# Map stage: PSUM bank rotation and waits of the window matmuls, order of the window, spread, hidden and output work on TensorE and ScalarE, and the hold ahead of the transposes

A Trainium2 kernel in raw Bass, reviewed for correctness before it was run.

## The reference

~~~python
import numpy as np
import jax
import jax.numpy as jnp
def _softmax(x, axis=-1):
    return jax.nn.softmax(x, axis=axis)
def _gelu(x):
    return jax.nn.gelu(x, approximate=True)
def _silu(x):
    return jax.nn.silu(x)
def _sigmoid(x):
    return jax.nn.sigmoid(x)
def _layernorm(x, axis=-1, eps=1e-5):
    m = jnp.mean(x, axis=axis, keepdims=True)
    v = jnp.var(x, axis=axis, keepdims=True)
    return (x - m) / jnp.sqrt(v + eps)
def _scatter_add(tgt, idx, src, axis=0):
    return tgt.at[idx].add(src)
def _segment_sum(src, seg, n):
    return jax.ops.segment_sum(src, seg, n)
kernel_name = 'mk_metaformer_d1_conv_nchw96_f94f06'
def setup_inputs(seed: int = 0):
    np.random.seed(seed)
    _w = jnp.asarray
    def _rec_inputs():
        import jax
        import jax.numpy as jnp
        _gk = jax.random.key(seed)
        x = -0.0004039 + 1 * jax.random.normal(jax.random.fold_in(_gk, 1), (2, 96, 256, 256), jnp.float32)
        return x
    x = _rec_inputs()
    def _L0_conv_setup():
        import jax, jax.numpy as jnp
        import numpy as np
        from functools import partial
        EPS = 1e-05
        def _positions(size, step, ps):
            pos = []
            for i in range(0, size + step - ps, step):
                t = i
                if i + ps > size:
                    t = size - ps
                pos.append(t)
            return np.asarray(pos, dtype=np.int32)
        def _div_factor(size, step, ps):
            f = np.ones(size, dtype=np.float32)
            for i in range(step, size + step - ps, step):
                top, down = (i, i + ps - step)
                if top + ps > size:
                    top = size - ps
                f[top:down] *= 0.5
            return f
        def _layernorm(x, w, b):
            m = jnp.mean(x, axis=-1, keepdims=True)
            v = jnp.var(x, axis=-1, keepdims=True)
            return (x - m) / jnp.sqrt(v + EPS) * w + b
        def _gelu(x):
            return jax.nn.gelu(x, approximate=False)
        HEADS = 4
        key = jax.random.key(seed)
        ks = jax.random.split(key, 8)
        dim, qk_dim, mlp_dim = (96, 64, 192)
        b, h, w = (2, 256, 256)
        s = lambda fan: 1.0 / np.sqrt(fan)
        return {'x': jax.random.normal(ks[0], (b, dim, h, w), jnp.float32), 'norm1_w': jnp.ones((dim,), jnp.float32), 'norm1_b': jnp.zeros((dim,), jnp.float32), 'wq': jax.random.normal(ks[1], (dim, qk_dim), jnp.float32) * s(dim), 'wk': jax.random.normal(ks[2], (dim, qk_dim), jnp.float32) * s(dim), 'wv': jax.random.normal(ks[3], (dim, dim), jnp.float32) * s(dim), 'wproj': jax.random.normal(ks[4], (dim, dim), jnp.float32) * s(dim), 'norm2_w': jnp.ones((dim,), jnp.float32), 'norm2_b': jnp.zeros((dim,), jnp.float32), 'fc1_w': jax.random.normal(ks[5], (dim, mlp_dim), jnp.float32) * s(dim), 'fc1_b': jnp.zeros((mlp_dim,), jnp.float32), 'dw_w': jax.random.normal(ks[6], (mlp_dim, 1, 5, 5), jnp.float32) * s(25), 'dw_b': jnp.zeros((mlp_dim,), jnp.float32), 'fc2_w': jax.random.normal(ks[7], (mlp_dim, dim), jnp.float32) * s(mlp_dim), 'fc2_b': jnp.zeros((dim,), jnp.float32), 'ps': 16}
    _L0_conv_all = _L0_conv_setup()
    _L0_conv_in = {k: v for k, v in _L0_conv_all.items() if k in ('norm1_w', 'norm1_b', 'wq', 'wk', 'wv', 'wproj', 'norm2_w', 'norm2_b', 'fc1_w', 'fc1_b', 'dw_w', 'dw_b', 'fc2_w', 'fc2_b', )}
    del _L0_conv_all
    def _L0_ffn_setup():
        import jax, jax.numpy as jnp
        import numpy as np
        def _float_quantize(x, exp_bits, man_bits):
            bias = 2 ** (exp_bits - 1) - 1
            _, e = jnp.frexp(x)
            e = e - 1
            e = jnp.maximum(e, 1 - bias)
            scale = jnp.exp2((e - man_bits).astype(x.dtype))
            q = jnp.round(x / scale) * scale
            max_val = jnp.asarray((2.0 - 2.0 ** (-man_bits)) * 2.0 ** bias, x.dtype)
            q = jnp.where(jnp.abs(q) > max_val, jnp.sign(q) * jnp.inf, q)
            return jnp.where(x == 0, jnp.zeros_like(x), q)
        EXP_MUL, MAN_MUL = (5, 2)
        EXP_ACC, MAN_ACC = (5, 10)
        q_mul = lambda x: _float_quantize(x, EXP_MUL, MAN_MUL)
        q_acc = lambda x: _float_quantize(x, EXP_ACC, MAN_ACC)
        def _qlinear(x, W, b):
            y = q_acc(jnp.einsum('bsk,nk->bsn', q_mul(x), q_mul(W)))
            return q_acc(y + q_mul(b))
        key = jax.random.key(seed)
        ks = jax.random.split(key, 5)
        n_embd, hidden = (96, 4 * 96)
        B, S = (16, 4096)
        s_in = 1.0 / np.sqrt(n_embd)
        s_h = 1.0 / np.sqrt(hidden)
        return {'x': jax.random.normal(ks[0], (B, S, n_embd), jnp.float32), 'W1': jax.random.normal(ks[1], (hidden, n_embd), jnp.float32) * s_in, 'b1': jax.random.normal(ks[2], (hidden,), jnp.float32) * s_in, 'W2': jax.random.normal(ks[3], (n_embd, hidden), jnp.float32) * s_h, 'b2': jax.random.normal(ks[4], (n_embd,), jnp.float32) * s_h}
    _L0_ffn_all = _L0_ffn_setup()
    _L0_ffn_in = {k: v for k, v in _L0_ffn_all.items() if k in ('W1', 'b1', 'W2', 'b2', )}
    del _L0_ffn_all
    return {
        "x": x,
        "L0_conv_norm1_w": _L0_conv_in["norm1_w"],
        "L0_conv_norm1_b": _L0_conv_in["norm1_b"],
        "L0_conv_wq": _L0_conv_in["wq"],
        "L0_conv_wk": _L0_conv_in["wk"],
        "L0_conv_wv": _L0_conv_in["wv"],
        "L0_conv_wproj": _L0_conv_in["wproj"],
        "L0_conv_norm2_w": _L0_conv_in["norm2_w"],
        "L0_conv_norm2_b": _L0_conv_in["norm2_b"],
        "L0_conv_fc1_w": _L0_conv_in["fc1_w"],
        "L0_conv_fc1_b": _L0_conv_in["fc1_b"],
        "L0_conv_dw_w": _L0_conv_in["dw_w"],
        "L0_conv_dw_b": _L0_conv_in["dw_b"],
        "L0_conv_fc2_w": _L0_conv_in["fc2_w"],
        "L0_conv_fc2_b": _L0_conv_in["fc2_b"],
        "L0_ffn_W1": _L0_ffn_in["W1"],
        "L0_ffn_b1": _L0_ffn_in["b1"],
        "L0_ffn_W2": _L0_ffn_in["W2"],
        "L0_ffn_b2": _L0_ffn_in["b2"],
    }
def reference(x, L0_conv_norm1_w, L0_conv_norm1_b, L0_conv_wq, L0_conv_wk, L0_conv_wv, L0_conv_wproj, L0_conv_norm2_w, L0_conv_norm2_b, L0_conv_fc1_w, L0_conv_fc1_b, L0_conv_dw_w, L0_conv_dw_b, L0_conv_fc2_w, L0_conv_fc2_b, L0_ffn_W1, L0_ffn_b1, L0_ffn_W2, L0_ffn_b2):
    import jax
    import jax.numpy as jnp
    def _L0_conv_ref(x, norm1_w, norm1_b, wq, wk, wv, wproj, norm2_w, norm2_b, fc1_w, fc1_b, dw_w, dw_b, fc2_w, fc2_b, ps):
        import jax, jax.numpy as jnp
        import numpy as np
        from functools import partial
        EPS = 1e-05
        def _positions(size, step, ps):
            pos = []
            for i in range(0, size + step - ps, step):
                t = i
                if i + ps > size:
                    t = size - ps
                pos.append(t)
            return np.asarray(pos, dtype=np.int32)
        def _div_factor(size, step, ps):
            f = np.ones(size, dtype=np.float32)
            for i in range(step, size + step - ps, step):
                top, down = (i, i + ps - step)
                if top + ps > size:
                    top = size - ps
                f[top:down] *= 0.5
            return f
        def _layernorm(x, w, b):
            m = jnp.mean(x, axis=-1, keepdims=True)
            v = jnp.var(x, axis=-1, keepdims=True)
            return (x - m) / jnp.sqrt(v + EPS) * w + b
        def _gelu(x):
            return jax.nn.gelu(x, approximate=False)
        HEADS = 4
        b, c, h, w = x.shape
        step = ps - 2
        if h == ps and w == ps:
            step = ps
        tops = _positions(h, step, ps)
        lefts = _positions(w, step, ps)
        nh, nw = (len(tops), len(lefts))
        n = nh * nw
        row_idx = tops[:, None] + np.arange(ps)
        col_idx = lefts[:, None] + np.arange(ps)
        crop = x[:, :, row_idx[:, None, :, None], col_idx[None, :, None, :]]
        tok = crop.transpose(0, 2, 3, 4, 5, 1).reshape(b * n, ps * ps, c)
        y = _layernorm(tok, norm1_w, norm1_b)
        qk_dim = wq.shape[1]
        hd_q = qk_dim // HEADS
        hd_v = c // HEADS
        q = (y @ wq).reshape(b * n, ps * ps, HEADS, hd_q).transpose(0, 2, 1, 3)
        k = (y @ wk).reshape(b * n, ps * ps, HEADS, hd_q).transpose(0, 2, 1, 3)
        v = (y @ wv).reshape(b * n, ps * ps, HEADS, hd_v).transpose(0, 2, 1, 3)
        scores = jnp.einsum('bhnd,bhmd->bhnm', q, k) / jnp.sqrt(jnp.float32(hd_q))
        attn = jax.nn.softmax(scores, axis=-1)
        out = jnp.einsum('bhnm,bhmd->bhnd', attn, v)
        out = out.transpose(0, 2, 1, 3).reshape(b * n, ps * ps, c)
        tok = out @ wproj + tok
        crop = tok.reshape(b, nh, nw, ps, ps, c).transpose(0, 5, 1, 2, 3, 4)
        acc = jnp.zeros_like(x)
        acc = acc.at[:, :, row_idx[:, None, :, None], col_idx[None, :, None, :]].add(crop)
        fh = jnp.asarray(_div_factor(h, step, ps))
        fw = jnp.asarray(_div_factor(w, step, ps))
        x2 = acc * fh[None, None, :, None] * fw[None, None, None, :]
        tok2 = x2.transpose(0, 2, 3, 1).reshape(b, h * w, c)
        y = _layernorm(tok2, norm2_w, norm2_b)
        y = _gelu(y @ fc1_w + fc1_b)
        mlp = y.shape[-1]
        ymap = y.transpose(0, 2, 1).reshape(b, mlp, h, w)
        dw = jax.lax.conv_general_dilated(ymap, dw_w, window_strides=(1, 1), padding=((2, 2), (2, 2)), dimension_numbers=('NCHW', 'OIHW', 'NCHW'), feature_group_count=mlp)
        dw = _gelu(dw + dw_b[None, :, None, None])
        y = y + dw.reshape(b, mlp, h * w).transpose(0, 2, 1)
        tok2 = y @ fc2_w + fc2_b + tok2
        return tok2.reshape(b, h, w, c).transpose(0, 3, 1, 2)
    def _L0_ffn_ref(x, W1, b1, W2, b2):
        import jax, jax.numpy as jnp
        import numpy as np
        def _float_quantize(x, exp_bits, man_bits):
            bias = 2 ** (exp_bits - 1) - 1
            _, e = jnp.frexp(x)
            e = e - 1
            e = jnp.maximum(e, 1 - bias)
            scale = jnp.exp2((e - man_bits).astype(x.dtype))
            q = jnp.round(x / scale) * scale
            max_val = jnp.asarray((2.0 - 2.0 ** (-man_bits)) * 2.0 ** bias, x.dtype)
            q = jnp.where(jnp.abs(q) > max_val, jnp.sign(q) * jnp.inf, q)
            return jnp.where(x == 0, jnp.zeros_like(x), q)
        EXP_MUL, MAN_MUL = (5, 2)
        EXP_ACC, MAN_ACC = (5, 10)
        q_mul = lambda x: _float_quantize(x, EXP_MUL, MAN_MUL)
        q_acc = lambda x: _float_quantize(x, EXP_ACC, MAN_ACC)
        def _qlinear(x, W, b):
            y = q_acc(jnp.einsum('bsk,nk->bsn', q_mul(x), q_mul(W)))
            return q_acc(y + q_mul(b))
        h = jax.nn.relu(_qlinear(x, W1, b1))
        y = _qlinear(h, W2, b2)
        return y
    def _gn(v, G=32, eps=1e-5):
        B_, C_, H_, W_ = v.shape
        g = v.reshape(B_, G, C_ // G, H_, W_)
        m = jnp.mean(g, axis=(2, 3, 4), keepdims=True)
        s = jnp.var(g, axis=(2, 3, 4), keepdims=True)
        return ((g - m) / jnp.sqrt(s + eps)).reshape(v.shape)
    def _ln_c(v, eps=1e-6):
        m = jnp.mean(v, axis=1, keepdims=True)
        s = jnp.var(v, axis=1, keepdims=True)
        return (v - m) / jnp.sqrt(s + eps)
    def _ln_t(v, eps=1e-5):
        m = jnp.mean(v, axis=-1, keepdims=True)
        s = jnp.var(v, axis=-1, keepdims=True)
        return (v - m) / jnp.sqrt(s + eps)
    def _to_tokens(v):
        B_, C_, H_, W_ = v.shape
        return v.reshape(B_, C_, H_ * W_).transpose(0, 2, 1)
    def _from_tokens(t, like):
        B_, C_, H_, W_ = like.shape
        return t.transpose(0, 2, 1).reshape(B_, C_, H_, W_)
    x = x + _L0_conv_ref(_ln_c(x), L0_conv_norm1_w, L0_conv_norm1_b, L0_conv_wq, L0_conv_wk, L0_conv_wv, L0_conv_wproj, L0_conv_norm2_w, L0_conv_norm2_b, L0_conv_fc1_w, L0_conv_fc1_b, L0_conv_dw_w, L0_conv_dw_b, L0_conv_fc2_w, L0_conv_fc2_b, 16)
    t = _to_tokens(x)
    t = t + _L0_ffn_ref(_ln_t(t), L0_ffn_W1, L0_ffn_b1, L0_ffn_W2, L0_ffn_b2)
    x = _from_tokens(t, x)
    return x
_drawn_inputs = setup_inputs
def setup_inputs(seed=0):
    import zlib
    import numpy as np
    out = dict(_drawn_inputs(seed))
    spreads = {'L0_conv_norm1_w': (1.0, 0.2),
     'L0_conv_norm1_b': (0.0, 0.1),
     'L0_conv_norm2_w': (1.0, 0.2),
     'L0_conv_norm2_b': (0.0, 0.1),
     'L0_conv_fc1_b': (0.0, 0.1),
     'L0_conv_dw_b': (0.0, 0.1),
     'L0_conv_fc2_b': (0.0, 0.1)}
    factors = {}
    for name, (base, spread) in spreads.items():
        noise = np.random.default_rng([zlib.crc32(name.encode()), seed]).standard_normal(out[name].shape)
        drawn = base * np.exp(spread * noise) if base else spread * noise
        out[name] = jnp.asarray(drawn.astype(out[name].dtype))
    for name, factor in factors.items():
        out[name] = (out[name] * factor).astype(out[name].dtype)
    return out
~~~

## The kernel before

This version passed the check below.

Parts that the change does not touch are left out, as marked.

~~~python
import concourse.bass as bass
from concourse import mybir
from contextlib import ExitStack
import numpy as np
B, C, H, W = 2, 96, 256, 256
HEADS, DQ, DV = 4, 16, 24
MLP, FFN = 192, 384
PATCH, STEP = 16, 14
NPOS = 19
LAST = NPOS - 1
PULL = LAST * STEP - (H - PATCH)
NSTRIP = B * NPOS
TOK = PATCH * W
PT = PATCH * PATCH
HP = H + 4
NCH = 16
CW = TOK // NCH
B_S, B_ST, B_QK, B_V, B_O, B_PR = 0, 2, 4, 5, 6, 7
fp32, bf16, fp16, fp8 = mybir.dt.float32, mybir.dt.bfloat16, mybir.dt.float16, mybir.dt.float8e5
ALU, ACT, AX = mybir.AluOpType, mybir.ActivationFunctionType, mybir.AxisListType
def hold(eng, passed, signal, count):
    eng.wait_ge(signal, count)
    eng.sem_inc(passed, 1)
def norm_stage(nc, x, ident, stat_sel, bcast_sel, xhat, rnorm, nblk=B * H * W // TOK):
    ctx = ExitStack()
    with ctx:
        def sb(name, shape, dt=fp32):
            return ctx.enter_context(nc.sbuf_tensor(name, shape, dt))
        def sem(name):
            return ctx.enter_context(nc.semaphore(name))
        X = [sb(f"X{i}", [C, TOK]) for i in range(2)]
        XH = [sb(f"XH{i}", [C, TOK]) for i in range(2)]
        SQ = sb("SQ", [C, 4, 2 * CW])
        STD = sb("STD", [C, CW])
        VR = sb("VR", [C, CW])
        RCP = sb("RCP", [C, 2, CW])
        RES = sb("RES", [C, 2, CW])
        PART = sb("PART", [C, CW], bf16)
        RB = sb("RB", [C, CW], bf16)
        EPS = sb("EPS", [C, 2])
        SSEL = sb("SSEL", [C, NCH, C])
        MEANW = sb("MEANW", [C, C])
        BSEL32 = sb("BSEL32", [C, NCH, C])
        BSEL = sb("BSEL", [C, NCH, C], bf16)
        P = ctx.enter_context(nc.psum_tensor("P0", [128, 8, 512], fp32))
# ... lines 46 to 48 left out
        (pe_mean, pe_var, pe_bc) = (sem(n) for n in ("pe_mean0", "pe_var0", "pe_bc0"))
        (act_sq, act_std) = (sem(n) for n in ("act_sq0", "act_std0"))
        (dve_init, dve_cen, dve_step, dve_parts, dve_rn, dve_xh) = (sem(n) for n in (
            "dve_init0", "dve_cen0", "dve_step0", "dve_parts0", "dve_rn", "dve_xh0"))
        VSTEPS = 7
        BPI = H * W // TOK
# ... lines 55 to 93 left out
        def pipeline(eng, front, back):
            front(0, 0, None)
            with eng.Fori(0, nblk // 2 - 1) as k:
                i = eng.snap(k * 2)
# ... lines 98 to 105 left out
        def _(pe):
            T = nc.tensor
            pe.wait_ge(w_loaded, 48)
            pe.wait_ge(dve_init, 1)
            def front(par, i, k):
                pe.wait_ge(x_loaded[par], 16 if k is None else k * 16 + 16)
                def mean(j):
                    T.matmul(P[0:C, j % 4, :], MEANW[:, :], X[par][:, pair(j)], start=True, stop=True).then_inc(pe_mean, 1)
# ... lines 114 to 134 left out
        def _(act):
            A = nc.scalar
            act.wait_ge(dve_init, 1)
            def front(par, i, k):
# ... lines 139 to 143 left out
                act.wait_ge(pe_var, i * 8 + 8)
                A.activation(STD[:, :], P[0:C, 4 + par, 0:CW], ACT.Sqrt, bias=EPS[:, 0:1]).then_inc(act_std, 1)
                act.wait_ge(dve_step, i * VSTEPS + 3)
                A.activation(STD[:, :], VR[:, :], ACT.Sqrt, bias=EPS[:, 1:2]).then_inc(act_std, 1)
            pipeline(act, front, lambda par, i: None)
        @block.vector
        def _(dve):
            V = nc.vector
# ... lines 152 to 159 left out
            def chain(par, i):
                v0 = i * VSTEPS
                steps = [0]
                def small(ins):
                    steps[0] += 1
                    ins.then_inc(dve_step, 1)
                    dve.wait_ge(dve_step, v0 + steps[0])
                dve.wait_ge(act_std, i * 2 + 1)
                small(V.reciprocal(RCP[:, 0, :], STD[:, :]))
                small(V.tensor_tensor(VR[:, :], P[0:C, 4 + par, 0:CW], RCP[:, 0, :], ALU.mult))
# ... lines 170 to 177 left out
                assert steps[0] == VSTEPS
                dve.wait_ge(act_std, i * 2 + 2)
                if not isinstance(i, int) or i > 0:
                    dve.wait_ge(r_stored, i * 16)
                V.reciprocal(RCP[:, 1, :], STD[:, :]).then_inc(dve_rn, 1)
# ... lines 183 to 203 left out
def attention_stage(nc, xhat, rnorm, n1w, n1b, wq, wk, wv, wproj, ident, overlap, x2map, nstrip=NSTRIP):
    ctx = ExitStack()
    with ctx:
        def sb(name, shape, dt=fp32):
            return ctx.enter_context(nc.sbuf_tensor(name, shape, dt))
        def sem(name):
            return ctx.enter_context(nc.semaphore(name))
        XH = sb("XHS", [C + 1, 2 * PATCH, W])
        RN = sb("RNS", [C + 1, 2 * PATCH, W])
        ACC = sb("ACC", [C, 2 * PATCH, W])
        CARRY = sb("CARRY", [C, 2 * PATCH, W])
        SHARE = sb("SHARE", [C, PATCH, W])
        ZERO = sb("ZERO", [C, 1])
        WQKV = sb("WQKV", [C + 1, 3 * 128])
        RAW = sb("RAW", [C, 3 * 128])
        NW = sb("NW", [C, 2])
        WP = sb("WP", [128, C])
        IDN = sb("IDN", [128, 2, 128])
        WIN = sb("WIN", [C + 1, 2, PT])
        QKB = sb("QKB", [128, 2 * PT], bf16)
        QBM = sb("QBM", [128, HEADS, PT], bf16)
        QFM = sb("QFM", [128, HEADS, PT])
        KF = sb("KF", [128, 2, PT])
        V = sb("V", [128, 2, 2, 128])
        NM = sb("NM", [128, 2, 128])
        PROB = sb("PROB", [128, 4, 2 * PT])
        OT = sb("OT", [128, PT])
        RSUM = sb("RSUM", [128, 2 * HEADS])
        ON = sb("ON", [128, 2, 128])
        ONT = sb("ONT", [128, PT])
        P = ctx.enter_context(nc.psum_tensor("P1", [128, 8, 512], fp32))
# ... lines 235 to 243 left out
        W_LOADS = 7 + HEADS
        PADS = 32
        NWINS = nstrip * NPOS
        assert NWINS % 2 == 0
        QR = PATCH // 4
        heads = lambda t, o: t[:, o:o + 128].rearrange("c (h d) -> c h d", h=HEADS)
        in_image = dict(skip_runtime_bounds_check_because="windows and strips lie in the image by their shapes")
        block = ctx.enter_context(nc.Block())
        @block.sync
# ... lines 253 to 314 left out
        def _(pool):
            G = nc.gpsimd
# ... lines 317 to 319 left out
            def window(g, half, col):
                par = nc.s_assert_within(pool.snap(g - (g // 2) * 2), 0, 1, **in_image) if not isinstance(g, int) else g % 2
                if not isinstance(g, int) or g >= 2:
                    hold(pool, pool_passed, pe_v, g - 1)
                at = lambda t: t[:, bass.ds(half, PATCH), bass.ds(col, PATCH)]
                dst = WIN[:, bass.ds(par, 1), :].rearrange("c a (r w) -> c (a r) w", w=PATCH)
                G.tensor_tensor(dst, at(XH), at(RN), ALU.mult).then_inc(win_ready, 1)
            def windows(s, g0, half, finish):
                hold(pool, pool_passed, x_loaded, s * 32 + 32)
                for j in range(3):
# ... lines 330 to 333 left out
                for part in range(2):
                    with pool.Fori(4 * part, 4 * part + 4) as k:
                        for u in range(2):
                            j = k * 2 + (3 + u)
                            col = nc.s_assert_within(pool.snap(j * STEP - (j // LAST) * PULL), 0, W - PATCH, **in_image)
                            window(pool.snap(g0 + j), half, col)
                            if u == 0 and part == 0 and finish:
                                quarter(s - 1, k)
                if finish:
                    pool.sem_inc(pool_done, 1)
            def quarter(s, k):
# ... lines 345 to 360 left out
                hold(pool, pool_passed, pool_step, st + 4)
            windows(0, 0, 0, False)
            with pool.Fori(1, nstrip) as s:
                half = nc.s_assert_within(pool.snap((s - (s // 2) * 2) * PATCH), 0, PATCH, **in_image)
                windows(s, pool.snap(s * NPOS), half, True)
            pool.wait_ge(dve_acc, NWINS + 1)
            pool.wait_ge(share_loaded, nstrip * 16)
# ... lines 368 to 371 left out
        def _(pe):
            T = nc.tensor
# ... lines 374 to 479 left out
        def _(act):
            A = nc.scalar
# ... lines 482 to 492 left out
            def step(par, g, g4, prev, follow):
                if prev:
                    out_t(g)
                for u in range(4):
                    if follow and u == 1:
                        keep(1 - par, g + 1)
                    if prev and u == 2:
                        out_nt(g)
                    act.wait_ge(pe_st, g4 + (u + 1))
# ... lines 502 to 513 left out
        def _(dve):
            V_ = nc.vector
# ... lines 516 to 524 left out
            dve.wait_ge(w_loaded, 16 * W_LOADS)
            V_.tensor_scalar(WQKV[0:C, :], RAW[:, :], NW[:, 0:1], None, ALU.mult)
            dve.wait_ge(pe_bias, 1)
            V_.tensor_copy(WQKV[C:C + 1, :], P[C:C + 1, B_QK, 0:3 * 128]).then_inc(dve_step, 1)
# ... lines 529 to 536 left out
            def keys(g):
                par = nc.s_assert_within(dve.snap(g - (g // 2) * 2), 0, 1, **in_image) if not isinstance(g, int) else g % 2
                V_.tensor_copy(KF[:, bass.ds(par, 1), :], P[:, B_QK, PT:2 * PT].unsqueeze(1))
            def row_max(u, g4):
# ... lines 541 to 543 left out
            def normalise(g):
# ... lines 545 to 548 left out
                V_.tensor_tensor(ON[:, :, :].rearrange("p a (h d) -> p (a h) d", d=32), o,
                                 RSUM[:, :].unsqueeze(2).to_broadcast([128, 2 * HEADS, 32]), ALU.mult).then_inc(dve_on, 1)
            def step(g, g4, last=None, follow=True):
                dve.wait_ge(pe_mt, g + 1)
                for h in range(HEADS):
                    V_.tensor_copy(QFM[32 * h:32 * h + 32, h, :], P[32 * h:32 * h + 32, B_QK, 0:PT]).then_inc(dve_qf, 1)
                if last:
                    last(g - 1)
                if not isinstance(g, int) or g > 0:
                    normalise(g)
                if follow:
# ... lines 560 to 572 left out
            def strip(s, half, g0, h0, final):
                dve.wait_ge(stored, s * 16 + (PADS - 16))
                step(g0 + 2, h0 + 8, add(half, 0, 0))
                with dve.Fori(0, 7 if final else 8) as k:
                    g = dve.snap(k * 2 + g0)
                    g4 = dve.snap(k * 8 + h0)
# ... lines 579 to 581 left out
                if final:
# ... lines 583 to 586 left out
                    wide(g0 + 19)
                else:
                    step(g0 + 19, h0 + 76, add(half, 17 * STEP))
                    step(g0 + 20, h0 + 80, wide)
# ... lines 591 to 601 left out
RO, RI = 10, 14
WX, WI = 5, 9
NWIN = 52
WP2 = WX * NWIN + 4
MSTRIP = 26
MPULL = MSTRIP * RO - H
NS2 = B * MSTRIP
KW, MW = RI * WI, RO * WX
TI, TO = RI * WP2, RO * W
LW = TI // NCH
FT = 2 * W
NF = TO // FT
NG = NWIN // 4
GP = 8
NCG = C // (2 * GP)
def map_stage(nc, x, n2w, n2b, fc1w, fc1b, dww, dwb, fc2w, fc2b, w1, b1, w2, b2, ident, stat_sel, bcast_sel, taps, inside,
              x2map, out, nstrip=NS2):
    ctx = ExitStack()
    with ctx:
        def sb(name, shape, dt=fp32):
            return ctx.enter_context(nc.sbuf_tensor(name, shape, dt))
        def sem(name):
            return ctx.enter_context(nc.semaphore(name))
        X2 = sb("X2", [C, RI, WP2])
        XN = sb("XN", [C + 1, WP2, RI])
        T = sb("T", [C, 2 * TO])
        Y1 = sb("Y1", [128, MLP, NWIN])
        WC = sb("WC", [KW + 1, MLP * MW + 64 - MW])
        Z2 = sb("Z2", [128, C, NWIN])
        Z = sb("Z", [C, 2, WX * NWIN * RO])
        SQ = sb("SQ2", [C, 4, FT])
        STD = sb("STD2", [C, CW])
        STD3 = sb("STD3", [C, CW])
        RCP = sb("RCP2", [C, CW])
        RES = sb("RES2", [C, 2, CW])
        PART = sb("PART2", [C, CW], bf16)
        RB = [sb(f"RB2{i}", [C, CW], bf16) for i in range(2)]
# ... lines 639 to 643 left out
        EPS = sb("EPSB", [C, 1])
        NW = sb("NW2", [C, 3])
        FC1 = sb("FC1", [C + 1, MLP])
        FB = sb("FB", [C + 1, MLP])
        FC2 = sb("FC2", [C, 2, C])
        W1Q = sb("W1Q", [C, FFN], fp8)
        W2Q = sb("W2Q", [128, 3, C], fp8)
        BQ = sb("BQ", [128, 4], fp8)
        BF = sb("BF", [128, 4])
        IDN = sb("IDN2", [128, 128])
        SSEL = sb("SSEL2", [C, NCH, C])
        MEANW = sb("MEANW2", [C, C])
        BSEL = sb("BSEL2", [C, NCH, C], bf16)
        P = ctx.enter_context(nc.psum_tensor("P2", [128, 8, 512], fp32))
        y1f = Y1[:, :, :].rearrange("p c w -> p (c w)")
        TAPS = y1f[0:26, 0:MW * (KW + 1)].rearrange("t (m k) -> t m k", m=MW)
        DW = y1f[0:26, 6400:6400 + MLP]
        BSEL32 = y1f[0:C, 6592:6592 + NCH * C].rearrange("c (n k) -> c n k", n=NCH)
        RAW1 = y1f[0:C, 8128:8128 + MLP]
        W1R = y1f[0:C, 8320:8320 + FFN]
        W2R = y1f[0:128, 8704:8704 + 3 * C].rearrange("k (f n) -> k f n", f=3)
        BR = y1f[0:128, 9000:9004]
        xnf = XN[:, :, :].rearrange("c w r -> c (w r)")
        x2c = lambda j: X2[:, :, j * (WP2 // 8):(j + 1) * (WP2 // 8)].rearrange("c r w -> c w r")
        CN = Z2[0:C, :, :].rearrange("p c w -> p (c w)")[:, 0:TO]
        xv = x.rearrange("b c h w -> c b (h w)")
        ov = out.rearrange("b c h w -> c b (h w)")
        (w_loaded, x2_loaded, in_loaded, xo_loaded, stored) = (sem(n) for n in (
            "w_loaded2", "x2_loaded", "in_loaded", "xo_loaded", "stored2"))
        (dve_init, dve_prep, dve_w, dve_ones, dve_cen, dve_step, dve_parts2, dve_parts3, dve_xn, dve_z, dve_sum) = (sem(n) for n in (
            "dve_init2", "dve_prep", "dve_w2", "dve_ones", "dve_cen2", "dve_step2", "dve_parts2", "dve_parts3", "dve_xn", "dve_z", "dve_sum"))
        (dve_cen3, dve_t8, dve_g16, dve_h8, dve_y) = (sem(n) for n in ("dve_cen3", "dve_t8", "dve_g16", "dve_h8", "dve_yq"))
        (pe_bias, pe_tap, pe_mean, pe_var, pe_bc, pe_win, pe_z1, pe_conv, pe_zt, pe_fc2) = (sem(n) for n in (
            "pe_bias2", "pe_tap", "pe_mean2", "pe_var2", "pe_bc2", "pe_win", "pe_z1", "pe_conv", "pe_zt", "pe_fc2"))
        (pe_mean3, pe_var3, pe_bc3, pe_h, pe_y) = (sem(n) for n in ("pe_mean3", "pe_var3", "pe_bc3", "pe_h", "pe_y"))
        (act_sq, act_std, act_win, act_z1, act_conv, act_sq3, act_std3, act_h, act_y) = (sem(n) for n in (
            "act_sq2", "act_std2", "act_win", "act_z1", "act_conv", "act_sq3", "act_std3", "act_h", "act_y"))
        (pool_x, pool_out) = (sem(n) for n in ("pool_x", "pool_out"))
        W_LOADS = 21
        VSTEPS = 5
        LP = 2 * LW
        NZ = 6
# ... lines 686 to 695 left out
        in_image = dict(skip_runtime_bounds_check_because="strips lie in the image by their shapes")
        dve_passed, pe_passed, sp_passed = sem("dve_passed2"), sem("pe_passed2"), sem("sp_passed2")
        block = ctx.enter_context(nc.Block())
        @block.sync
# ... lines 700 to 772 left out
        def _(pool):
            G = nc.gpsimd
            def begin(u):
                n = u * 16 + 16 if isinstance(u, int) else pool.snap(u * 16 + 16)
                pool.wait_ge(xo_loaded, n)
                pool.wait_ge(x2_loaded, n)
                t = T[:, bass.ds(half_of(pool, u), TO)].rearrange("c (r w) -> c r w", w=W)
                G.tensor_tensor(t, t, X2[:, 2:2 + RO, 2:2 + W], ALU.add).then_inc(pool_x, 1)
            def end(u):
                o0 = u * NF if isinstance(u, int) else pool.snap(u * NF)
                half = half_of(pool, u)
                for j in range(NF):
# ... lines 785 to 793 left out
        def _(pe):
            M = nc.tensor
            pe.wait_ge(w_loaded, 16 * W_LOADS)
            M.matmul(P[C:C + 1, 7, 0:MLP], NW[:, 1:2], RAW1, start=True, stop=True).then_inc(pe_bias, 1)
            for m in range(MW):
                if m >= 4:
                    pe.wait_ge(dve_prep, m - 3)
                M.matmul(P[0:KW + 1, m % 4, 0:MLP], TAPS[:, m, :], DW, start=True, stop=True).then_inc(pe_tap, 1)
            pe.wait_ge(dve_w, 1)
            def mean2(v, j):
# ... lines 804 to 814 left out
            def spread2(v, j):
                if j == 0:
                    pe.wait_ge(dve_parts2, v + 1)
                if j >= 2:
                    pe.wait_ge(dve_xn, v * 8 + (j - 1))
                for c in (2 * j, 2 * j + 1):
                    m = M.matmul(P[0:C, 5 + j % 2, (c % 2) * LW:(c % 2 + 1) * LW], BSEL[:, c, :], RB[0][:, 0:LW], start=True, stop=True)
                m.then_inc(pe_bc, 1)
            def fc2(n5, j):
                if j >= 2:
                    pe.wait_ge(dve_sum, n5 + (j - 1))
                zr = Z[:, :, 0:W * RO].rearrange("c a (x y) -> c a y x", y=RO)
                for half in range(2):
                    m = M.matmul(P[0:C, j % 2, :], FC2[:, half, :], zr[:, half, 2 * j:2 * j + 2, :], start=(half == 0), stop=(half == 1))
                m.then_inc(pe_fc2, 1)
            def mean3(half3, n5, j):
                pe.wait_ge(dve_sum, n5 + (j + 1))
                if j >= 2:
                    pe.wait_ge(dve_cen3, n5 + (j - 1))
                M.matmul(P[0:C, 2 + j % 2, :], MEANW[:, :], T[:, tch(half3, j)], start=True, stop=True).then_inc(pe_mean3, 1)
            def var3(n5, j):
                pe.wait_ge(act_sq3, n5 + (j + 1))
                for c in (2 * j, 2 * j + 1):
                    m = M.matmul(P[0:C, 4, 0:CW], SSEL[:, c, :], SQ[:, j % 2, (c % 2) * CW:(c % 2 + 1) * CW],
                                 start=(c == 0), stop=(c == 2 * NF - 1))
                m.then_inc(pe_var3, 1)
            def spread3(n5, j):
                if j >= 1:
                    pe.wait_ge(dve_t8, n5 + j)
                for c in (2 * j, 2 * j + 1):
                    m = M.matmul(P[0:C, 4, (c % 2) * CW:(c % 2 + 1) * CW], BSEL[:, c, :], RB[1][:, :], start=True, stop=True)
                m.then_inc(pe_bc3, 1)
            def hidden(n5, j):
                hold(pe, pe_passed, dve_t8, n5 + (j + 1))
                if j >= 1:
                    hold(pe, pe_passed, act_h, n5 + j)
                for f in range(3):
                    m = M.matmul(P[:, f, :], W1Q[:, f * 128:(f + 1) * 128], T8[:, j % 2, :], start=True, stop=True)
                m.then_inc(pe_h, 1)
            def output(n5, j):
                hold(pe, pe_passed, dve_h8, n5 + (j + 1))
                if j >= 1:
                    hold(pe, pe_passed, act_y, n5 + j)
                for f in range(3):
                    m = M.matmul(P[0:C, 3, :], W2Q[:, f, :], H8[:, f, :], start=(f == 0), stop=(f == 2))
                m.then_inc(pe_y, 1)
            def windows(v, *rs):
                for r in rs:
                    if r == 0:
                        pe.wait_ge(in_loaded, v * 16 + 16)
                        pe.wait_ge(dve_xn, v * 8 + 8)
                    if r >= 3:
                        pe.wait_ge(act_win, v * (2 * NG) + (r - 2))
                    for i in range(2):
                        w = 2 * r + i
                        m = M.matmul(P[0:KW, 5 + r % 3, i * MLP:(i + 1) * MLP],
                                     xnf[:, RI * WX * w:RI * WX * w + KW], FC1[:, :], start=True, stop=True)
                    m.then_inc(pe_win, 1)
            def second_half(n1, n5, half3, v):
                def beside(piece, *js):
                    if v is not None:
                        for j in js:
                            piece(v, j)
                fc2(n5, 0)
                fc2(n5, 1)
                beside(spread2, 0, 1)
                fc2(n5, 2)
                mean3(half3, n5, 0)
                beside(spread2, 2)
                fc2(n5, 3)
                mean3(half3, n5, 1)
                var3(n5, 0)
                beside(spread2, 3)
                fc2(n5, 4)
                mean3(half3, n5, 2)
                var3(n5, 1)
                beside(spread2, 4)
                mean3(half3, n5, 3)
                var3(n5, 2)
                beside(spread2, 5)
                mean3(half3, n5, 4)
                var3(n5, 3)
                beside(spread2, 6)
                var3(n5, 4)
                beside(spread2, 7)
                beside(windows, 0, 1, 2, 3, 4)
                pe.wait_ge(dve_parts3, n1)
                spread3(n5, 0)
                beside(windows, 5)
                hidden(n5, 0)
                spread3(n5, 1)
                beside(windows, 6, 7, 8)
                hidden(n5, 1)
                spread3(n5, 2)
                beside(windows, 9, 10)
                output(n5, 0)
                beside(windows, 11, 12)
                hidden(n5, 2)
                spread3(n5, 3)
                beside(windows, 13, 14)
                output(n5, 1)
                spread3(n5, 4)
                beside(windows, 15, 16)
                hidden(n5, 3)
                beside(windows, 17, 18)
                output(n5, 2)
                beside(windows, 19, 20)
                hidden(n5, 4)
                beside(windows, 21, 22)
                output(n5, 3)
                beside(windows, 23, 24, 25)
                output(n5, 4)
            def first_half(n13, n12, n6, n14, v):
                def beside(piece, *js):
                    if v is not None:
                        for j in js:
                            piece(v, j)
                pe.wait_ge(act_win, n13 + 2 * NG)
                for k in range(2 * NZ):
                    half, x0, x1 = zcols(k)
                    if k >= 2:
                        pe.wait_ge(act_z1, n12 + (k - 1))
                    M.matmul(P[0:C, 6 + k % 2, 0:(x1 - x0) * RO], FC1[:, half * C:(half + 1) * C], XN[:, 2 + x0:2 + x1, 2:2 + RO],
                             start=True, stop=True).then_inc(pe_z1, 1)
                for q in range(NCG):
                    if q >= 2:
                        pe.wait_ge(act_conv, n6 + (q - 1))
                    for i in range(2 * GP):
                        c = 2 * GP * q + i
                        for half in range(2):
                            m = M.matmul(P[64 * half:64 * half + 64, 2 * (q % 2) + i // GP, (i % GP) * NWIN:(i % GP + 1) * NWIN],
                                         WC[:, (half * C + c) * MW:(half * C + c) * MW + 64], Y1[0:KW + 1, half * C + c, :], start=True, stop=True)
                    m.then_inc(pe_conv, 1)
                    if q < 4:
                        beside(mean2, 2 * q, 2 * q + 1)
                    if q == 0:
                        pe.wait_ge(act_z1, n12 + 2 * NZ)
                    if 1 <= q < 5:
                        beside(var2, 2 * q - 2, 2 * q - 1)
                pe.wait_ge(act_conv, n6 + NCG)
                if v is not None:
                    hold(pe, pe_passed, dve_cen, v * 8 + 8)
                    hold(pe, pe_passed, act_std, v + 1)
                for q in range(7):
                    ws = range(8 * q, min(8 * q + 8, NWIN))
                    for half in range(2):
                        if q >= 2:
                            hold(pe, pe_passed, dve_z, n14 + (2 * q - 3 + half))
                        for i, w in enumerate(ws):
                            m = M.transpose(P[0:C, 4 + 2 * (q % 2) + half, i * MW:(i + 1) * MW], Z2[64 * half:64 * half + MW, :, w],
                                            IDN[64 * half:64 * half + MW, 64 * half:64 * half + MW])
                        m.then_inc(pe_zt, 1)
                pe.wait_ge(dve_z, n14 + 14)
            for j in range(8):
                mean2(0, j)
                if j >= 1:
                    var2(0, j - 1)
            var2(0, 7)
            for j in range(8):
                spread2(0, j)
            windows(0, *range(2 * NG))
            with pe.Fori(0, nstrip - 1) as u:
                v = pe.snap(u + 1)
                first_half(pe.snap(u * (2 * NG)), pe.snap(u * (2 * NZ)), pe.snap(u * NCG), pe.snap(u * 14), v)
                second_half(v, pe.snap(u * NF), half_of(pe, u), v)
            last = nstrip - 1
            first_half(last * 2 * NG, last * 2 * NZ, last * NCG, last * 14, None)
            second_half(last + 1, last * NF, half_of(pe, last), None)
        @block.scalar
        def _(act):
            A = nc.scalar
            act.wait_ge(dve_w, 1)
            def square2(v, j):
                act.wait_ge(dve_cen, v * 8 + (j + 1))
                if j >= 2:
                    act.wait_ge(pe_var, v * 8 + (j - 1))
                A.activation(SQ[:, 2 + j % 2, 0:LP], xnf[0:C, lpair(j)], ACT.Square).then_inc(act_sq, 1)
            def std2(v):
                act.wait_ge(pe_var, v * 8 + 8)
                A.activation(STD[:, 0:LW], P[0:C, 7, 0:LW], ACT.Sqrt, bias=EPS[:, 0:1]).then_inc(act_std, 1)
            def square3(n5, j):
                act.wait_ge(dve_cen3, n5 + (j + 1))
                if j >= 2:
                    act.wait_ge(pe_var3, n5 + (j - 1))
                A.activation(SQ[:, j % 2, :], CN[:, fch(j)], ACT.Square).then_inc(act_sq3, 1)
            def hidden16(n5, j):
                act.wait_ge(pe_h, n5 + (j + 1))
                if j >= 1:
                    act.wait_ge(dve_g16, n5 + j)
                A.activation(H16[:, :, :], P[:, 0:3, :], ACT.Copy).then_inc(act_h, 1)
            def out16(n5, j):
                act.wait_ge(pe_y, n5 + (j + 1))
                act.wait_ge(pool_out, n5 + max(2, j + 1))
                A.activation(Y16[:, j % 2, :], P[0:C, 3, :], ACT.Copy).then_inc(act_y, 1)
            def windows(v, *rs):
                for r in rs:
                    act.wait_ge(pe_win, v * (2 * NG) + (r + 1))
                    A.activation(Y1[0:KW, :, 2 * r:2 * r + 2].rearrange("p c w -> p w c"),
                                 P[0:KW, 5 + r % 3, 0:2 * MLP].rearrange("p (w c) -> p w c", w=2), ACT.Gelu).then_inc(act_win, 1)
            def first_half(n12, n6, v):
                for k in range(2 * NZ):
                    act.wait_ge(pe_z1, n12 + (k + 1))
                    half, x0, x1 = zcols(k)
                    A.activation(Z[:, half, x0 * RO:x1 * RO], P[0:C, 6 + k % 2, 0:(x1 - x0) * RO], ACT.Gelu).then_inc(act_z1, 1)
                for q in range(NCG):
                    act.wait_ge(pe_conv, n6 + (q + 1))
                    b = 2 * (q % 2)
                    A.activation(Z2[:, 2 * GP * q:2 * GP * (q + 1), :].rearrange("p (a c) w -> p a (c w)", a=2),
                                 P[:, b:b + 2, 0:GP * NWIN], ACT.Gelu).then_inc(act_conv, 1)
                    if v is not None and q < 4:
                        square2(v, 2 * q)
                        square2(v, 2 * q + 1)
                if v is not None:
                    std2(v)
            def second_half(n5, v):
                def beside(*rs):
                    if v is not None:
                        windows(v, *rs)
                for j in range(NF):
                    square3(n5, j)
                act.wait_ge(pe_var3, n5 + NF)
                A.activation(STD3[:, :], P[0:C, 4, 0:CW], ACT.Sqrt, bias=EPS[:, 0:1]).then_inc(act_std3, 1)
                beside(0, 1, 2, 3, 4, 5)
                hidden16(n5, 0)
                beside(6, 7, 8)
                hidden16(n5, 1)
                beside(9, 10)
                out16(n5, 0)
                beside(11, 12)
                hidden16(n5, 2)
                beside(13, 14)
                out16(n5, 1)
                beside(15, 16)
                hidden16(n5, 3)
                beside(17, 18)
                out16(n5, 2)
                beside(19, 20)
                hidden16(n5, 4)
                beside(21, 22)
                out16(n5, 3)
                beside(23, 24, 25)
                out16(n5, 4)
            for j in range(8):
                square2(0, j)
            std2(0)
            windows(0, *range(2 * NG))
            with act.Fori(0, nstrip - 1) as u:
                v = act.snap(u + 1)
                first_half(act.snap(u * (2 * NZ)), act.snap(u * NCG), v)
                second_half(act.snap(u * NF), v)
            last = nstrip - 1
            first_half(last * 2 * NZ, last * NCG, None)
            second_half(last * NF, None)
        @block.vector
        def _(dve):
            V = nc.vector
            V.memset(BR, 0.0).then_inc(dve_init, 1)
            V.memset(EPS[:, :], 1e-5)
            V.memset(X2[:, :, 0:2], 0.0)
            V.memset(X2[:, :, 2 + W:WP2], 0.0)
            V.memset(WC[:, MLP * MW:], 0.0)
            wc = WC[:, 0:MLP * MW].rearrange("k (c m) -> k c m", m=MW)
            dve.wait_ge(w_loaded, 16 * W_LOADS)
            V.tensor_copy(BSEL[:, :, :], BSEL32)
            V.tensor_scalar(FC1[0:C, :], RAW1, NW[:, 0:1], None, ALU.mult)
            V.tensor_copy(W1Q[:, :], W1R, saturate=False)
            V.tensor_copy(W2Q[:, :, :], W2R, saturate=False)
            V.tensor_copy(BQ[:, :], BR, saturate=False).then_inc(dve_step, 1)
            dve.wait_ge(dve_step, 1)
            V.tensor_copy(BF[:, :], BQ[:, :])
            dve.wait_ge(pe_bias, 1)
            V.tensor_tensor(FC1[C:C + 1, :], P[C:C + 1, 7, 0:MLP], FB[C:C + 1, :], ALU.add)
            for m in range(MW):
                dve.wait_ge(pe_tap, m + 1)
                V.tensor_copy(wc[:, :, m], P[0:KW + 1, m % 4, 0:MLP]).then_inc(dve_prep, 1)
            dve.wait_ge(dve_prep, MW)
            V.memset(Y1[96:128, :, :], 1.0).then_inc(dve_w, 1)
            def parts(std, rb, n, v0, done, fill):
                steps = [0]
                def small(ins):
                    steps[0] += 1
                    ins.then_inc(dve_step, 1)
                    fill(steps[0])
                    dve.wait_ge(dve_step, v0 + steps[0])
                small(V.reciprocal(RCP[:, 0:n], std[:, 0:n]))
                small(V.tensor_copy(PART[:, 0:n], RCP[:, 0:n]))
# ... lines 1101 to 1111 left out
            def scale2(v, j):
                dve.wait_ge(pe_bc, v * 8 + (j + 1))
                V.tensor_tensor(xnf[0:C, lpair(j)], xnf[0:C, lpair(j)], P[0:C, 5 + j % 2, 0:LP], ALU.mult).then_inc(dve_xn, 1)
            def add_fc2(half3, n5, j):
                dve.wait_ge(pe_fc2, n5 + (j + 1))
# ... lines 1117 to 1126 left out
            def hidden8(n5, j):
# ... lines 1128 to 1130 left out
                for f in range(3):
                    g = V.tensor_scalar(G16[:, f, :], H16[:, f, :], BF[:, f:f + 1], None, ALU.add)
                g.then_inc(dve_g16, 1)
                if j + 2 < NF:
                    scale3(n5, j + 2)
                hold(dve, dve_passed, dve_g16, n5 + (j + 1))
                if j >= 1:
                    hold(dve, dve_passed, pe_y, n5 + j)
                V.tensor_scalar(H8[:, :, :], G16[:, :, :], 0.0, None, ALU.max, saturate=False).then_inc(dve_h8, 1)
            def out16(n5, j):
                dve.wait_ge(act_y, n5 + (j + 1))
                V.tensor_scalar(Y16[:, j % 2, :], Y16[:, j % 2, :], BF[0:C, 3:4], None, ALU.add).then_inc(dve_y, 1)
            def back(n14, *qs):
                for q in qs:
# ... lines 1145 to 1149 left out
            def first_half(n14, steps2, v):
                if v is None:
                    back(n14, *range(7))
                    return
                for j in range(8):
                    centre2(v, j)
                dve.wait_ge(act_std, v + 1)
                parts(STD, RB[0], LW, steps2, dve_parts2, lambda i: back(n14, i - 1))
                back(n14, 5, 6)
            def second_half(n1, n5, half3, steps3, v):
                def beside(piece, *js):
                    if v is not None:
                        for j in js:
                            piece(v, j)
# ... lines 1164 to 1180 left out
                dve.wait_ge(act_std3, n1)
                parts(STD3, RB[1], CW, steps3, dve_parts3, lambda i: None)
                scale3(n5, 0)
                scale3(n5, 1)
# ... lines 1185 to 1189 left out
            for j in range(8):
                centre2(0, j)
            dve.wait_ge(act_std, 1)
            parts(STD, RB[0], LW, 1, dve_parts2, lambda i: None)
            for j in range(8):
                scale2(0, j)
# ... lines 1196 to 1201 left out
            steps3 = last * 2 * VSTEPS + 1 + VSTEPS
            first_half(last * 14, None, None)
            second_half(last + 1, last * NF, half_of(dve, last), steps3, None)
def constants():
    f = np.float32
# ... lines 1207 to 1220 left out
    share = np.stack([np.outer(1 / count[t:t + PATCH], 1 / count).reshape(-1) for t in tops]).astype(f)
    taps = np.zeros((26, MW, KW + 1), f)
    for oy in range(RO):
        for ox in range(WX):
            m = ox * RO + oy
            for dy in range(5):
                for dx in range(5):
                    taps[dy * 5 + dx, m, (ox + dx) * RI + oy + dy] = 1.0
            taps[25, m, KW] = 1.0
    inside = np.zeros((HP, WP2), f)
    inside[2:2 + H, 2:2 + W] = 1.0
# ... lines 1232 to 1234 left out
def kernel(**inputs):
# ... lines 1236 to 1241 left out
    t = {n: nc.dram_tensor(n, a.shape, fp32, kind="ExternalInput").ap() for n, a in arrays.items()}
# ... lines 1243 to 1245 left out
    xhat = nc.dram_tensor("xhat", (C, B, H * W), fp32, kind="Internal").ap()
    rnorm = nc.dram_tensor("rnorm", (B, H * W), fp32, kind="Internal").ap()
    x2map = nc.dram_tensor("x2map", (C, B, HP * W), fp32, kind="Internal").ap()
    out = nc.dram_tensor("out", (B, C, H, W), fp32, kind="ExternalOutput").ap()
# ... lines 1250 to 1258 left out
~~~

## The change

The change keeps TensorE and ScalarE fed in the map stage. The window matmuls rotate their PSUM banks so that the first lands in bank 7, which the spread matmuls do not use. The next two then wait only for the scaling step that frees their own bank. More windows run while the norm statistics are being finished, each spread matmul is issued before the hidden matmul of the previous chunk, and the transposes wait for the standard deviation only where they first write its bank.

~~~diff
--- before.py
+++ after.py
@@ -861,14 +861,15 @@
             def windows(v, *rs):
                 for r in rs:
                     if r == 0:
                         pe.wait_ge(in_loaded, v * 16 + 16)
-                        pe.wait_ge(dve_xn, v * 8 + 8)
-                    if r >= 3:
+                    if r < 3:
+                        pe.wait_ge(dve_xn, v * 8 + (r + 6))
+                    else:
                         pe.wait_ge(act_win, v * (2 * NG) + (r - 2))
                     for i in range(2):
                         w = 2 * r + i
-                        m = M.matmul(P[0:KW, 5 + r % 3, i * MLP:(i + 1) * MLP],
+                        m = M.matmul(P[0:KW, 5 + (r + 2) % 3, i * MLP:(i + 1) * MLP],
                                      xnf[:, RI * WX * w:RI * WX * w + KW], FC1[:, :], start=True, stop=True)
                     m.then_inc(pe_win, 1)
             def second_half(n1, n5, half3, v):
                 def beside(piece, *js):
@@ -896,30 +897,30 @@
                 var3(n5, 3)
                 beside(spread2, 6)
                 var3(n5, 4)
                 beside(spread2, 7)
-                beside(windows, 0, 1, 2, 3, 4)
+                beside(windows, 0, 1, 2, 3, 4, 5, 6)
                 pe.wait_ge(dve_parts3, n1)
                 spread3(n5, 0)
-                beside(windows, 5)
+                beside(windows, 7, 8)
+                spread3(n5, 1)
                 hidden(n5, 0)
-                spread3(n5, 1)
-                beside(windows, 6, 7, 8)
+                beside(windows, 9, 10, 11)
+                spread3(n5, 2)
                 hidden(n5, 1)
-                spread3(n5, 2)
-                beside(windows, 9, 10)
+                beside(windows, 12, 13)
                 output(n5, 0)
-                beside(windows, 11, 12)
+                beside(windows, 14)
+                spread3(n5, 3)
                 hidden(n5, 2)
-                spread3(n5, 3)
-                beside(windows, 13, 14)
+                beside(windows, 15, 16)
                 output(n5, 1)
+                beside(windows, 17)
                 spread3(n5, 4)
-                beside(windows, 15, 16)
                 hidden(n5, 3)
-                beside(windows, 17, 18)
+                beside(windows, 18, 19)
                 output(n5, 2)
-                beside(windows, 19, 20)
+                beside(windows, 20)
                 hidden(n5, 4)
                 beside(windows, 21, 22)
                 output(n5, 3)
                 beside(windows, 23, 24, 25)
@@ -953,14 +954,15 @@
                         beside(var2, 2 * q - 2, 2 * q - 1)
                 pe.wait_ge(act_conv, n6 + NCG)
                 if v is not None:
                     hold(pe, pe_passed, dve_cen, v * 8 + 8)
-                    hold(pe, pe_passed, act_std, v + 1)
                 for q in range(7):
                     ws = range(8 * q, min(8 * q + 8, NWIN))
                     for half in range(2):
                         if q >= 2:
                             hold(pe, pe_passed, dve_z, n14 + (2 * q - 3 + half))
+                        elif q == 1 and half == 1 and v is not None:
+                            hold(pe, pe_passed, act_std, v + 1)
                         for i, w in enumerate(ws):
                             m = M.transpose(P[0:C, 4 + 2 * (q % 2) + half, i * MW:(i + 1) * MW], Z2[64 * half:64 * half + MW, :, w],
                                             IDN[64 * half:64 * half + MW, 64 * half:64 * half + MW])
                         m.then_inc(pe_zt, 1)
@@ -1009,9 +1011,9 @@
             def windows(v, *rs):
                 for r in rs:
                     act.wait_ge(pe_win, v * (2 * NG) + (r + 1))
                     A.activation(Y1[0:KW, :, 2 * r:2 * r + 2].rearrange("p c w -> p w c"),
-                                 P[0:KW, 5 + r % 3, 0:2 * MLP].rearrange("p (w c) -> p w c", w=2), ACT.Gelu).then_inc(act_win, 1)
+                                 P[0:KW, 5 + (r + 2) % 3, 0:2 * MLP].rearrange("p (w c) -> p w c", w=2), ACT.Gelu).then_inc(act_win, 1)
             def first_half(n12, n6, v):
                 for k in range(2 * NZ):
                     act.wait_ge(pe_z1, n12 + (k + 1))
                     half, x0, x1 = zcols(k)
@@ -1033,23 +1035,23 @@
                 for j in range(NF):
                     square3(n5, j)
                 act.wait_ge(pe_var3, n5 + NF)
                 A.activation(STD3[:, :], P[0:C, 4, 0:CW], ACT.Sqrt, bias=EPS[:, 0:1]).then_inc(act_std3, 1)
-                beside(0, 1, 2, 3, 4, 5)
+                beside(0, 1, 2, 3, 4, 5, 6, 7, 8)
                 hidden16(n5, 0)
-                beside(6, 7, 8)
+                beside(9, 10, 11)
                 hidden16(n5, 1)
-                beside(9, 10)
+                beside(12, 13)
                 out16(n5, 0)
-                beside(11, 12)
+                beside(14)
                 hidden16(n5, 2)
-                beside(13, 14)
+                beside(15, 16)
                 out16(n5, 1)
-                beside(15, 16)
+                beside(17)
                 hidden16(n5, 3)
-                beside(17, 18)
+                beside(18, 19)
                 out16(n5, 2)
-                beside(19, 20)
+                beside(20)
                 hidden16(n5, 4)
                 beside(21, 22)
                 out16(n5, 3)
                 beside(23, 24, 25)
~~~

## The check

The check is the build for the chip, then a run in the instruction-level simulator with its race detector on. The run must end, and the outputs must be finite and agree with the reference within bounds. The ways it can end:

A. it passes
B. a data race: two accesses to the same memory (SBUF, PSUM or DRAM) that nothing orders, a PSUM bank conflict among them
C. a semaphore race: a wait that different increments can meet, or an increment or clear that is not ordered with a wait and can change what the wait sees
D. deadlock or hang: instructions wait on each other for ever, whether the build finds the cycle, the simulator stops, or the run times out
E. NaN or inf turns up in an output or on the way
F. wrong values: finite, but they differ from the reference by more than the check allows
G. a read of memory that was never written or still holds another tile's data, or an access out of bounds
H. the build refuses the kernel: no space, an operand or instruction that the hardware rules do not allow, or a check of the builder such as low-precision accumulation
I. the chip stops the program with an error

## The review, before the run

**Window banks, the riskiest place.** Window `r` now uses bank `5 + (r + 2) % 3`, so r = 0, 1, 2, 3 use 7, 5, 6, 7. The matmul and the Gelu read both changed.
- `spread2` uses `5 + j % 2`, so j = 6 leaves bank 5 and j = 7 leaves bank 6 for `scale2` to read.
- r = 1 (bank 5) waits for `dve_xn` v*8+7, so `scale2(6)` is done. r = 2 (bank 6) waits for v*8+8, so `scale2(7)` is done.
- r = 0 (bank 7) waits for v*8+6. Bank 7 was last used by the q = 5, half = 1 transposes, and `pe.wait_ge(dve_z, n14 + 14)` covers their reader.
- In the prologue, bank 7 was last read by `std2(0)`. `spread2` waits for `dve_parts2`, which follows `act_std`.
- From r = 3 on, `act_win` v*26 + (r-2) means window r-3, the previous user of the same bank, was read.

**Window data under the weaker wait.** `LW` = 14*264/16 = 231, so each `scale2` covers 462 columns. Windows r = 0..2 read `xnf` up to column 5*70+126 = 476, which pieces 0 and 1 cover. Six finished pieces are enough. The pieces still in flight start at 2772, so nothing overlaps. Every r ≥ 3 follows r = 2 on TensorE, which waited for all eight. The mask row's `in_loaded` wait stays on r = 0.

**The moved `act_std` hold.** `std2` reads bank 7 only. Transposes write `4 + 2 * (q % 2) + half`, so q = 0 uses banks 4 and 5, q = 1 uses 6 and 7. q = 1, half = 1 is the first to touch bank 7, and the hold sits immediately before it.
- Bank 6 last held z1 output, covered by `pe.wait_ge(act_z1, n12 + 2 * NZ)`.
- The `mean2` banks are not shown, but z1 occupies 6 and 7 and the convolutions 0 to 3 while it runs, so they are 4 and 5. The `dve_cen` hold stays first.
- `Z2` is covered by the full `act_conv` wait. The last strip has no `std2`, hence the `v is not None` test.

**spread3 before hidden.** `spread3(j)` needs `dve_t8` n5+j, the same count `hidden(j-1)` needs, so moving it earlier adds no dependency.
- Bank 4 is free because `scale3(j-1)` has read it. Before `spread3(0)`, `dve_parts3` orders the `STD3` read.
- `T8` has two halves. `scale3(2)` runs in `hidden8(0)` behind hidden 0's result, so the half is free.
- `hidden` keeps banks 0–2 and `output` bank 3, with their holds unchanged.

**Deadlock.** After the statistics, TensorE issues windows 0–6, s0, 7–8, s1, h0, 9–11, s2, h1, 12–13, o0, 14, s3, h2, 15–16, o1, 17, s4, h3, 18–19, o2, 20, h4, 21–22, o3, 23–25, o4. ScalarE consumes windows, hidden and output in the same order.
- Window r needs window r-3 read. h(j) needs h(j-1) evacuated. o(j) needs `H8` from h(j) and o(j-1) evacuated. Each lies earlier in the list.
- Window 24 needs window 21 read, which sits behind `hidden16(4)`; h4 is already issued.
- `scale3(4)` runs in `hidden8(2)` and needs s4, which precedes h3.
- Windows 3–6 need ScalarE past `STD3`, which needs only `var3(4)`, issued earlier. VectorE's `dve_parts3` needs no window.

**Counts.** Both engines cover windows 0 to 25 once, so `pe_win` and `act_win` still advance 26 = 2*NG per strip. The next `first_half` waits for all of them before z1 reuses 6 and 7. `pe_passed` gains and loses nothing. Each changed wait is on a semaphore fed by one engine in order.

**Numerics, shapes.** The same operands go through the same operations. Bank width use (384 of 512) and `start=True, stop=True` are unchanged.

Least trusted: the window waits against `scale2`, where r = 0 and 1 run while VectorE still reads banks 5 and 6. The numbers close it.

Chances: A 90, B 4, C 1, D 2, E 0.5, F 1, G 0.5, H 0.5, I 0.5.

Forecast: A

## The result

The version passed the check.

## Which parts matter

Each of these was run through the same check:

- the change without its part at lines 865 to 866 (from `pe.wait_ge(dve_xn, v * 8 + 8)`) of the kernel before: passed the check
- the change without its part at lines 870 to 870 (from `m = M.matmul(P[0:KW, 5 + r % 3, i * MLP:(i + 1) * MLP],`) of the kernel before: failed with a data race ("PsumBankConflict: PSUM bank conflict (core 0): DVE READ(P2) and the earlier PE WRITE(P2) both use PSUM bank 5, partitions 0-31, and nothing orders them: the earlier instruction is PE instruction #26644 and engine DVE is only synchronized with PE instructions through #26640. Two engines may not access one 2048-byte PSUM bank within the same 32-partition quadrant at the same time, reads included and whether or not their bytes overlap (here partitions 0-125 on PE and 0-95 on DVE): the bank is one single-ported RAM per partition and the hardware does not arb")
- the change without its part at lines 1013 to 1051 (from `P[0:KW, 5 + r % 3, 0:2 * MLP].rearrange("p (w c) -> p w c", w=2), ACT.`) of the kernel before: failed with a data race ("PsumBankConflict: PSUM bank conflict (core 0): Activation READ(P2) and the earlier DVE READ(P2) both use PSUM bank 5, partitions 0-31, and nothing orders them: the earlier instruction is DVE instruction #13201 and engine Activation is only synchronized with DVE instructions through #13200. Two engines may not access one 2048-byte PSUM bank within the same 32-partition quadrant at the same time, reads included and whether or not their bytes overlap (here partitions 0-95 on DVE and 0-125 on Activation): the bank is one single-ported RAM per partition and t")

## Why

The version passed. The runs with a part left out separate the bank rotation, which is load-bearing, from the relaxed wait, which the pass does not need.

**Banks of the window matmuls.** TensorE writes `P[0:KW, 5 + (r + 2) % 3, ...]` and ScalarE reads the same expression, so windows 0, 1, 2 use banks 7, 5, 6. The last two `spread2` pieces sit in bank 5 (j = 6) and bank 6 (j = 7), where `scale2` reads them. Window 0 stays out of both.

Leaving out either half of the rotation fails on bank 5.
- With TensorE on the old rotation, the tool reports "DVE READ(P2) and the earlier PE WRITE(P2) both use PSUM bank 5". The partitions, 0-125 and 0-95, fit a window matmul (`KW` = 126) beside a `scale2` read (`C` = 96). Window 0 would land in bank 5 after a wait that covers only six scaled pieces.
- With ScalarE on the old rotation and the old order, the conflict is between two reads: "Activation READ(P2) and the earlier DVE READ(P2)". ScalarE is synchronised through DVE #13200 and the conflicting read is #13201. That fits a Gelu of bank 5 ordered only behind `scale2(5)` while `scale2(6)` reads the bank.

**The staged wait.** `pe.wait_ge(dve_xn, v * 8 + (r + 6))` gives +6, +7, +8.
- Window 1 needs `scale2(6)` to have released bank 5, and that is the seventh increment.
- Window 2 needs `scale2(7)` for bank 6, the eighth.
- Window 0 needs no `dve_xn` count for bank 7. Its +6 is already met, because `spread2(7)` waited for `v * 8 + (j - 1)` = v*8+6 just before.

With the old wait for all eight pieces kept, the version also passes, so correctness does not need the relaxation. One less on window 1 would leave `scale2(6)` unordered with its write (not run).

**Data under that wait.** Windows 0 to 2 read `xnf` columns 0 to 475. Two scaled pieces of `LP` = 462 columns reach 923, provided `lpair(j)` (its definition is left out) takes consecutive pieces. Window 3 and later follow window 2 on TensorE, behind all eight.

**The moved hold.** `std2` reads bank 7. Transposes write `4 + 2 * (q % 2) + half`, so bank 7 first appears at q = 1, half = 1. `elif q == 1 and half == 1 and v is not None:` puts the hold directly before those transposes. Moving it one group later would let them write bank 7 while `std2` may still read it (not run). The number of `hold` calls per strip is unchanged, so `pe_passed` still gains the same count per strip.

**The new order.** `spread3(j)` waits for `dve_t8` n5+j, a count that `hidden(j-1)` also needs. Issuing it first adds no requirement. TensorE and ScalarE both go through windows 0 to 25 once, with hidden and output work in the same relative order. The last scaling step is `scale3(4)`, reached inside `hidden8(2)`. It needs `spread3(4)`, which TensorE issues before `hidden(3)`.

**What is not settled.** No run isolates the moved hold or TensorE's reordering; both appear only together with other parts of the change. The run without ScalarE's part dropped its bank and its order together. It shows the conflict but not whether the old order alone would work.

## On a chip

No chip run is shown, so whether the new order shortens the kernel is open. The Trainium skill's PSUM page says two engines on one bank and quadrant at the same time raise an error and can corrupt data, reads against reads included. The pass shows that the simulator's detector found no such pair.

## The review in hindsight

The forecast was right. The deciding step was matching the banks of the last two `spread2` pieces (5 and 6) to window banks 7, 5, 6 and showing that +7 and +8 are the exact counts that free them. The runs with either half of the rotation left out fail on bank 5, the place the review called least trusted.

It could have gone one step further. It showed that six finished pieces are enough for the columns read, but not that `spread2(7)` has already waited for that count, so window 0's `dve_xn` wait is redundant. The pass with the old, stronger wait does not test this, since that wait includes the count of six.

## What to carry to other kernels

When a wait is split into one count per PSUM bank, list which bank each last pending reader holds and check that each new writer's count includes that reader's increment. A bank rotation lives in the writer and the reader alike; changing one alone put two engines on one bank here, once as a write with a read and once as two reads. Keeping the old, stronger wait was harmless here. Audit the relaxed counts, the bank indices they assume and the data that the earlier start reads.
